# A change to a kernel

A Trainium2 kernel in Tile. Each change is traced through the code before it is run; then its result is given, and at the end why.

## The inputs

The reference program's inputs, by name, type and shape:

~~~text
x: float32 [2, 96, 128, 128]
L0_conv_in_w: float32 [4, 384, 96]
L0_conv_conv_w: float32 [4, 192, 4]
L0_conv_conv_b: float32 [4, 192]
L0_conv_xproj_w: float32 [4, 38, 192]
L0_conv_dt_w: float32 [4, 192, 6]
L0_conv_dt_b: float32 [4, 192]
L0_conv_A_log: float32 [4, 192, 16]
L0_conv_Dp: float32 [4, 192]
L0_conv_outp_w: float32 [4, 96, 192]
L0_conv_fuse_w: float32 [96, 384]
L0_conv_fuse_b: float32 [96]
L0_ffn_W1: float32 [384, 96]
L0_ffn_b1: float32 [384]
L0_ffn_W2: float32 [96, 384]
L0_ffn_b2: float32 [96]
L1_conv_kernel: float32 [96, 96, 3, 3]
L1_ffn_W1: float32 [384, 96]
L1_ffn_b1: float32 [384]
L1_ffn_W2: float32 [96, 384]
L1_ffn_b2: float32 [96]
~~~

## The kernel

This version passes the check below.

~~~python
from contextlib import ExitStack
import numpy as np
import concourse.bass as bass
import concourse.tile as tile
from concourse import mybir
from concourse._compat import with_exitstack
F32 = mybir.dt.float32
F16 = mybir.dt.float16
BF16 = mybir.dt.bfloat16
F8 = mybir.dt.float8e5
AF = mybir.ActivationFunctionType
ALU = mybir.AluOpType
PSUM = bass.MemoryType.PSUM
DRAM = bass.MemoryType.DRAM
NB = 2
C = 96
W = 128
L = W * W
T = 512
NT = L // T
R = T // W
S = 16
RK = 6
DI = 192
HID = 384
PAIRS = ((0, 2), (1, 3))
NG = 3
AHEAD = 3
DTO = 96
@with_exitstack
def tile_metaformer(ctx: ExitStack, tc: tile.TileContext, a: dict, out: bass.AP):
    nc = tc.nc
    cpool = ctx.enter_context(tc.tile_pool(name="const", bufs=1))
    accp = ctx.enter_context(tc.tile_pool(name="accp", bufs=1))
    dpool = ctx.enter_context(tc.tile_pool(name="dram", bufs=2, space=DRAM))
    def const(name, shape):
        t = cpool.tile(list(shape), F32, name=name)
        nc.sync.dma_start(t, a[name])
        return t
    mean_w = cpool.tile([C, C], F32, name="mean_w")
    nc.vector.memset(mean_w, 1.0 / C)
    eps_c = cpool.tile([128, 1], F32, name="eps_c")
    nc.vector.memset(eps_c, 1e-6)
    eps_t = cpool.tile([128, 1], F32, name="eps_t")
    nc.vector.memset(eps_t, 1e-5)
    bcast_w = const("bcast_w", (128, R, C))
    ident = const("ident", (128, 128))
    inz = const("inz", (C, 4, DI))
    convb = const("convb", (128, 2, NG))
    bdw = const("bdw", (128, 2, NG, DTO + 2 * RK))
    cw = const("cw", (128, 2, NG, 2 * S))
    dtw = const("dtw", (2 * RK, 2, NG * 128))
    dtb = const("dtb", (128, 2, NG))
    dskip = const("dskip", (128, 2, NG))
    fuseb = const("fuseb", (C, 1))
    amat = cpool.tile([128, 2, NG, S], F32, name="amat")
    sel = cpool.tile([96, S, 2, 128], BF16, name="sel")
    gmat = cpool.tile([128, 2, NG + 1, C], F32, name="gmat")
    inx = cpool.tile([C, 4, 4, DI], F32, name="inx")
    nc.vector.memset(gmat, 0.0)
    with tc.tile_pool(name="prep", bufs=1) as pp, tc.tile_pool(name="prep_ps", bufs=2, space=PSUM) as pps:
        alog = pp.tile([128, 2, NG, S], F32, name="alog")
        nc.sync.dma_start(alog, a["alog"])
        nc.scalar.activation(alog, alog, AF.Exp)
        nc.vector.tensor_scalar_mul(amat, alog, -1.0)
        onehot = pp.tile([96, 2, S], F32, name="onehot")
        nc.sync.dma_start(onehot, a["onehot"])
        for d in range(2):
            nc.vector.tensor_copy(sel[:, :, d, :], onehot[:, d, :, None].broadcast_to((96, S, 128)))
        inxw = pp.tile([C, 4, DI], F32, name="inxw")
        nc.sync.dma_start(inxw, a["inx"])
        taps = pp.tile([C, 4, 4, DI], F32, name="taps")
        nc.sync.dma_start(taps, a["taps"].broadcast_to((C, 4, 4, DI)))
        for d in range(4):
            nc.vector.tensor_tensor(inx[:, d], taps[:, d], inxw[:, d, None, :].broadcast_to((C, 4, DI)), ALU.mult)
        outw = pp.tile([C, 4, DI], F32, name="outw")
        nc.sync.dma_start(outw, a["outw"])
        fusew = pp.tile([C, 4, C], F32, name="fusew")
        nc.sync.dma_start(fusew, a["fusew"])
        for pi, (da, db) in enumerate(PAIRS):
            pieces = [
                (slice(0, 128), da, 0, 128),
                (slice(0, 64), da, 128, 192),
                (slice(64, 128), db, 0, 64),
                (slice(0, 128), db, 64, 192),
            ]
            for g, (rows, d, lo, hi) in enumerate(pieces):
                ps = pps.tile([128, C], F32, name="ps")
                nc.tensor.matmul(ps[rows, :], outw[:, d, lo:hi], fusew[:, d, :], start=True, stop=True)
                nc.vector.tensor_copy(gmat[rows, pi, g, :], ps[rows, :])
    def layernorm(x, eps, dst, wp, psp, **cast):
        pm = psp.tile([C, T], F32, name="pm", tag="pln", bufs=3)
        nc.tensor.matmul(pm, mean_w, x, start=True, stop=True)
        xm = wp.tile([C, T], F32, name="xm")
        nc.vector.tensor_tensor(xm, x, pm, ALU.subtract)
        sq = wp.tile([C, T], F32, name="sq")
        nc.scalar.activation(sq, xm, AF.Square)
        pv = psp.tile([128, W], F32, name="pv", bufs=1)
        for q in range(R):
            nc.tensor.matmul(
                pv[32 * q : 32 * q + 32, :], mean_w[:, 0:32], sq[:, q * W : (q + 1) * W], start=True, stop=True
            )
        sd = wp.tile([128, W], F32, name="sd")
        nc.scalar.activation(sd, pv, AF.Sqrt, bias=eps)
        nc.vector.reciprocal(sd, sd)
        pr = psp.tile([C, T], F32, name="pr", tag="pln", bufs=3)
        for q in range(R):
            nc.tensor.matmul(pr[:, q * W : (q + 1) * W], bcast_w[:, q, :], sd, start=True, stop=True)
        if len(dst.shape) == 3:
            xm, pr = (v.rearrange("c (h w) -> c h w", w=W) for v in (xm, pr))
        nc.vector.tensor_tensor(dst, xm, pr, ALU.mult, **cast)
    def normalize(b, acc, xnr, xnc):
        blk = 4 * T
        with tc.tile_pool(name="n1", bufs=1) as full, tc.tile_pool(name="n2", bufs=2) as wp, tc.tile_pool(
            name="n_ps", bufs=2, space=PSUM
        ) as psp:
            xn = full.tile([C, L], F32, name="xn")
            for j in range(L // blk):
                sl = bass.ts(j, blk)
                nc.sync.dma_start(acc[:, sl], a["x"][b, :, sl])
            for j in range(L // blk):
                for i in range(4):
                    sl = bass.ds(j * blk + i * T, T)
                    layernorm(acc[:, sl], eps_c[:, 0:1], xn[:, sl], wp, psp)
                sl = bass.ts(j, blk)
                nc.sync.dma_start(xnr[:, sl], xn[:, sl])
            cols = xn.rearrange("c (h w) -> c w h", w=W)
            for j in range(L // blk):
                st = wp.tile([C, blk], F32, name="st")
                half = blk // W // 2
                for i, eng in enumerate((nc.gpsimd.tensor_copy, nc.scalar.copy)):
                    eng(
                        st[:, i * half * W : (i + 1) * half * W].rearrange("c (w h) -> c w h", h=W),
                        cols[:, j * 2 * half + i * half : j * 2 * half + (i + 1) * half, :],
                    )
                nc.sync.dma_start(xnc[:, bass.ts(j, blk)], st)
    def mamba(acc, xnr, xnc):
        with ExitStack() as st:
            pool = lambda n, bufs, **kw: st.enter_context(tc.tile_pool(name=n, bufs=bufs, **kw))
            io, one, two, gen = pool("io", 2), pool("one", 1), pool("two", 2), pool("gen", 6)
            ps_bc, ps_y, ps_m = (pool(n, k, space=PSUM) for n, k in (("ps_bc", 2), ("ps_y", 1), ("ps_m", 3)))
            rows_d = pool("rows_d", 3, space=DRAM)
            hst = one.tile([128, NG, S], F32, name="hst")
            acc_w = acc.rearrange("c (h w) -> c w h", w=W)
            def misc():
                return ps_m.tile([128, T], F32, name="misc")
            def inproj(pi, g, w, src, taps):
                ps = misc()
                for k in taps:
                    se = {"start": k == taps[0], "stop": k == taps[-1]}
                    for d, rows, lo, hi in (
                        ((0, slice(0, 128), 0, 128),),
                        ((0, slice(0, 64), 128, 192), (1, slice(64, 128), 0, 64)),
                        ((1, slice(0, 128), 64, 192),),
                    )[g]:
                        nc.tensor.matmul(ps[rows, :], w(PAIRS[pi][d], k, lo, hi), src[d][:, k : k + T], **se)
                return ps
            def prologue(pi, i, d):
                rev = pi == 1
                lo = L - (i + 1) * T if rev else i * T
                src = []
                for n, dram in (("xa", xnr), ("xb", xnc)):
                    t = io.tile([C, T + 3], F32, name=n)
                    if i == 0:
                        nc.gpsimd.memset(t[:, T : T + 3] if rev else t[:, 0:3], 0.0)
                        nc.sync.dma_start(t[:, 0:T] if rev else t[:, 3 : T + 3], dram[:, lo : lo + T])
                    else:
                        nc.sync.dma_start(t, dram[:, lo : lo + T + 3] if rev else dram[:, lo - 3 : lo + T])
                    src.append(t[:, ::-1] if rev else t)
                yield
                d["xc"], d["sz"], d["dt"], d["dtu"] = [], [], [], []
                ps = []
                for g in range(NG):
                    ps.append(inproj(pi, g, lambda dd, k, lo, hi: inx[:, dd, k, lo:hi], src, (0, 1, 2, 3)))
                    yield
                for g in range(NG):
                    xc = gen.tile([128, T], F32, name="xc")
                    nc.scalar.activation(xc, ps[g], AF.Silu, bias=convb[:, pi, g : g + 1])
                    d["xc"].append(xc)
                for g in range(NG):
                    z = inproj(pi, g, lambda dd, k, lo, hi: inz[:, dd, lo:hi], src, (3,))
                    sz = gen.tile([128, T], F32, name="sz", bufs=5)
                    nc.scalar.activation(sz, z, AF.Silu)
                    d["sz"].append(sz)
                nc.scalar.preload_act_table_set("natural_log_exp_and_others")
                yield
                ps = misc()
                for g in range(NG):
                    nc.tensor.matmul(ps[0 : 2 * S, :], cw[:, pi, g, :], d["xc"][g], start=g == 0, stop=g == NG - 1)
                crow = one.tile([2 * S, T], F32, name="crow")
                nc.scalar.copy(crow, ps[0 : 2 * S, :])
                d["cd"] = rows_d.tile([2 * S, T], F32, name="cd")
                nc.sync.dma_start(d["cd"], crow)
                yield
                ps = misc()
                for g in range(NG):
                    nc.tensor.matmul(ps[0 : DTO + 2 * RK, :], bdw[:, pi, g, :], d["xc"][g], start=g == 0, stop=g == NG - 1)
                parts = two.tile([96, T], BF16, name="parts")
                nc.scalar.copy(parts, ps[0:96, :])
                rest = one.tile([96, T], F32, name="rest")
                nc.vector.tensor_tensor(rest, ps[0:96, :], parts, ALU.subtract)
                dtr = one.tile([2 * RK, T], F32, name="dtr")
                nc.scalar.copy(dtr, ps[DTO : DTO + 2 * RK, :])
                yield
                mid = one.tile([96, T], BF16, name="mid")
                nc.gpsimd.tensor_copy(mid, rest)
                nc.vector.tensor_copy(parts[32:64, :], mid[32:64, :])
                nc.gpsimd.tensor_tensor(parts[64:96, :], rest[64:96, :], mid[64:96, :], ALU.subtract)
                d["parts"] = parts
                yield
                for g in range(NG):
                    ps = misc()
                    nc.tensor.matmul(ps, dtw[:, pi, g * 128 : (g + 1) * 128], dtr, start=True, stop=True)
                    bias = dtb[:, pi, g : g + 1]
                    e = one.tile([128, T], F32, name="e")
                    nc.scalar.activation(e, ps, AF.Abs, bias=bias)
                    dt = gen.tile([128, T], F32, name="dt", bufs=4)
                    nc.scalar.activation(dt, ps, AF.Relu, bias=bias)
                    nc.scalar.activation(e, e, AF.Exp, scale=-1.0)
                    yield
                    q = one.tile([128, T], F32, name="q")
                    nc.vector.tensor_scalar(q, e, 1.0, 1.0, ALU.add, ALU.subtract)
                    ln = one.tile([128, T], F32, name="ln")
                    nc.scalar.activation(ln, e, AF.Ln, bias=1.0)
                    nc.gpsimd.tensor_tensor(q, e, q, ALU.subtract)
                    nc.gpsimd.tensor_tensor(ln, ln, q, ALU.add)
                    nc.gpsimd.tensor_tensor(dt, dt, ln, ALU.add)
                    dtu = gen.tile([128, T], F32, name="dtu", bufs=4)
                    nc.gpsimd.tensor_tensor(dtu, dt, d["xc"][g], ALU.mult)
                    d["dt"].append(dt)
                    d["dtu"].append(dtu)
                    yield
            def c_rows(d, g, s):
                cs = gen.tile([128, 2, T], F32, name="cs", bufs=4)
                for half in range(2) if g == 1 else (slice(None),):
                    rows = slice(half * 64, half * 64 + 64) if g == 1 else half
                    at = s + S * (half if g == 1 else g // 2)
                    n = 64 if g == 1 else 128
                    nc.sync.dma_start(cs[rows], d["cd"][None, at : at + 2, :].broadcast_to((n, 2, T)))
                return cs
            def inputs_of(pi, d, g, s):
                bp = ps_bc.tile([128, 2, T], F32, name="bc")
                for j in range(2):
                    w = sel[:, s + j, :, :].rearrange("k d m -> k (d m)")[:, 64 * g : 64 * g + 128]
                    nc.tensor.matmul(bp[:, j, :], w, d["parts"], start=True, stop=True)
                da = two.tile([128, 2, T], F32, name="da")
                for j in range(2):
                    nc.scalar.activation(da[:, j, :], d["dt"][g], AF.Exp, scale=amat[:, pi, g, s + j : s + j + 1])
                return bp, da
            def scans(i, d, g, s, y, cs, bp, da):
                nc.vector.tensor_tensor(bp, d["dtu"][g][:, None, :].broadcast_to((128, 2, T)), bp, ALU.mult)
                h = two.tile([128, 2, T], F32, name="h")
                for j in range(2):
                    nc.vector.tensor_tensor_scan(
                        h[:, j, :], da[:, j, :], bp[:, j, :],
                        0.0 if i == 0 else hst[:, g, s + j : s + j + 1], ALU.mult, ALU.add,
                    )
                nc.scalar.copy(hst[:, g, s : s + 2], h[:, :, T - 1])
                hc = two.tile([128, 2, T], F32, name="hc")
                nc.gpsimd.tensor_tensor(hc, h, cs, ALU.mult)
                for j in range(2):
                    nc.tensor.matmul(y, ident, hc[:, j, :], start=s + j == 0, stop=s + j == S - 1)
            def finish(pi, i, d, g, y):
                rev = pi == 1
                lo = L - (i + 1) * T if rev else i * T
                t = one.tile([128, T], F32, name=f"yg{g}")
                nc.vector.scalar_tensor_tensor(t, d["xc"][g], dskip[:, pi, g : g + 1], y, ALU.mult, ALU.add)
                nc.gpsimd.tensor_tensor(t, t, d["sz"][g], ALU.mult)
                d["yg"].append(t[:, ::-1] if rev else t)
                yg = d["yg"]
                if g == 1:
                    po = misc()[0:C, :]
                    nc.tensor.matmul(po, gmat[:, pi, 0, :], yg[0], start=True, stop=False)
                    nc.tensor.matmul(po, gmat[:, pi, 1, :], yg[1], start=False, stop=True)
                    dst = acc[:, lo : lo + T]
                    if pi == 0:
                        nc.vector.scalar_tensor_tensor(dst, po, fuseb[:, 0:1], dst, ALU.add, ALU.add)
                    else:
                        nc.vector.tensor_tensor(dst, dst, po, ALU.add)
                elif g == 2:
                    po = misc()[0:C, :]
                    nc.tensor.matmul(po, gmat[:, pi, 2, :], yg[1], start=True, stop=False)
                    nc.tensor.matmul(po, gmat[:, pi, 3, :], yg[2], start=False, stop=True)
                    dst = acc_w[:, lo // W : lo // W + R, :]
                    nc.vector.tensor_tensor(dst, dst, po.rearrange("c (w h) -> c w h", h=W), ALU.add)
            st.enter_context(tc.manual_schedule(engines={mybir.EngineType.Activation}))
            steps = [(pi, i) for pi in range(2) for i in range(NT)]
            units = [(g, s) for g in range(NG) for s in range(0, S, 2)]
            nu = len(units)
            state = [{"yg": []} for _ in steps] + [{}] * 2
            for _ in prologue(*steps[0], state[0]):
                pass
            cs = {k: c_rows(state[0], *units[k]) for k in range(AHEAD)}
            got = inputs_of(steps[0][0], state[0], *units[0])
            for n, (pi, i) in enumerate(steps):
                last = n + 1 == len(steps)
                d, nxt = state[n], state[n + 1]
                ahead = iter(()) if last else prologue(*steps[n + 1], nxt)
                for u, (g, s) in enumerate(units):
                    if s == 0:
                        y = ps_y.tile([128, T], F32, name="y")
                    k = u + AHEAD
                    if k < nu or not last:
                        cs[k] = c_rows(state[n + k // nu], *units[k % nu])
                    if u + 1 < nu:
                        coming = inputs_of(pi, d, *units[u + 1])
                    else:
                        for _ in ahead:
                            pass
                        coming = None if last else inputs_of(steps[n + 1][0], nxt, *units[0])
                    scans(i, d, g, s, y, cs[u], *got)
                    got = coming
                    if s == S - 2:
                        finish(pi, i, d, g, y)
                    if u >= 2:
                        next(ahead, None)
                cs = {k - nu: v for k, v in cs.items() if k >= nu}
    def ffn_and_conv(b, acc):
        with ExitStack() as st:
            pool = lambda n, bufs, **kw: st.enter_context(tc.tile_pool(name=n, bufs=bufs, **kw))
            one, wp = pool("f1", 1), pool("f2", 3)
            psp = pool("f_ps", 2, space=PSUM)
            kw = one.tile([C, 9, C], F32, name="kw")
            nc.sync.dma_start(kw, a["kw"])
            layers = []
            for n in range(2):
                w1f = one.tile([C, HID], F32, name=f"w1f{n}")
                nc.sync.dma_start(w1f, a[f"w1_{n}"])
                w1 = one.tile([C, HID], F8, name=f"w1{n}")
                nc.vector.tensor_copy(w1, w1f, saturate=False)
                w2f = one.tile([128, 3, C], F32, name=f"w2f{n}")
                nc.sync.dma_start(w2f, a[f"w2_{n}"])
                w2 = one.tile([128, 3, C], F8, name=f"w2{n}")
                nc.vector.tensor_copy(w2, w2f, saturate=False)
                bs = []
                for name, rows, cols in ((f"b1_{n}", 128, 3), (f"b2_{n}", C, 1)):
                    bf = one.tile([rows, cols], F32, name=f"f{name}")
                    nc.sync.dma_start(bf, a[name])
                    b8 = one.tile([rows, cols], F8, name=f"q{name}")
                    nc.vector.tensor_copy(b8, bf, saturate=False)
                    bq = one.tile([rows, cols], F32, name=name)
                    nc.vector.tensor_copy(bq, b8)
                    bs.append(bq)
                layers.append((w1, w2, *bs))
            pad = one.tile([C, W + 2, W + 2], F32, name="pad")
            for edge in (pad[:, 0, :], pad[:, W + 1, :], pad[:, :, 0], pad[:, :, W + 1]):
                nc.gpsimd.memset(edge, 0.0)
            def ffn(n, r):
                w1, w2, b1, b2 = layers[n]
                x = acc[:, r * T : (r + 1) * T]
                xq = wp.tile([C, T], F8, name="xq")
                layernorm(x, eps_t[:, 0:1], xq, wp, psp, saturate=False)
                hq = wp.tile([128, 3, T], F8, name="hq")
                for m in range(3):
                    ph = psp.tile([128, T], F32, name="ph")
                    nc.tensor.matmul(ph, w1[:, m * 128 : (m + 1) * 128], xq, start=True, stop=True)
                    h16 = wp.tile([128, T], F16, name="h16")
                    nc.scalar.copy(h16, ph)
                    nc.vector.tensor_scalar(h16, h16, b1[:, m : m + 1], 0.0, ALU.add, ALU.max)
                    nc.vector.tensor_copy(hq[:, m, :], h16, saturate=False)
                po = psp.tile([C, T], F32, name="po")
                for m in range(3):
                    nc.tensor.matmul(po, w2[:, m, :], hq[:, m, :], start=m == 0, stop=m == 2)
                y16 = wp.tile([C, T], F16, name="y16")
                nc.scalar.copy(y16, po)
                nc.vector.tensor_scalar(y16, y16, b2[:, 0:1], None, ALU.add)
                nc.gpsimd.tensor_tensor(x, x, y16, ALU.add)
            for r in range(NT + 1):
                if r < NT:
                    ffn(0, r)
                    layernorm(
                        acc[:, r * T : (r + 1) * T], eps_c[:, 0:1],
                        pad[:, 1 + r * R : 1 + (r + 1) * R, 1 : 1 + W], wp, psp,
                    )
                if r > 0:
                    sl = slice((r - 1) * T, r * T)
                    pc = psp.tile([C, T], F32, name="pc", tag="po")
                    for t in range(9):
                        ky, kx = t // 3, t % 3
                        rows = pad[:, (r - 1) * R + ky : r * R + ky, kx : kx + W]
                        nc.tensor.matmul(pc, kw[:, t, :], rows, start=t == 0, stop=t == 8)
                    nc.vector.tensor_tensor(acc[:, sl], acc[:, sl], pc, ALU.add)
                    ffn(1, r - 1)
                    nc.sync.dma_start(out[b, :, sl], acc[:, sl])
    for b in range(NB):
        acc = accp.tile([C, L], F32, name="acc")
        xnr = dpool.tile([C, L], F32, name="xnr")
        xnc = dpool.tile([C, L], F32, name="xnc")
        normalize(b, acc, xnr, xnc)
        mamba(acc, xnr, xnc)
        ffn_and_conv(b, acc)
def _layout(v):
    f = np.float32
    order = [d for pair in PAIRS for d in pair]
    rows = lambda w: w[order].reshape(2, NG, 128, -1).transpose(2, 0, 1, 3)
    xw = v["L0_conv_xproj_w"]
    bdw = np.zeros((2, 2 * DI, DTO + 2 * RK), f)
    cw = np.zeros((2, 2 * DI, 2 * S), f)
    dtw = np.zeros((2 * RK, 2, 2 * DI), f)
    for pi, pair in enumerate(PAIRS):
        for k, d in enumerate(pair):
            at = slice(k * DI, (k + 1) * DI)
            for copy in range(3):
                to = slice(copy * 32 + k * S, copy * 32 + (k + 1) * S)
                bdw[pi, at, to] = xw[d, RK : RK + S].T
            cw[pi, at, k * S : (k + 1) * S] = xw[d, RK + S :].T
            bdw[pi, at, DTO + k * RK : DTO + (k + 1) * RK] = xw[d, :RK].T
            dtw[k * RK : (k + 1) * RK, pi, at] = v["L0_conv_dt_w"][d].T
    grouped = lambda w: w.reshape(2, NG, 128, -1).transpose(2, 0, 1, 3)
    bcast = np.zeros((128, R, C), f)
    for q in range(R):
        bcast[32 * q, q, :] = 1.0
    out = {
        "x": v["x"].reshape(NB, C, L),
        "bcast_w": bcast,
        "ident": np.eye(128, dtype=f),
        "onehot": np.tile(np.eye(2 * S, dtype=f), (3, 1)).reshape(96, 2, S),
        "inx": v["L0_conv_in_w"][:, :DI].transpose(2, 0, 1),
        "inz": v["L0_conv_in_w"][:, DI:].transpose(2, 0, 1),
        "taps": v["L0_conv_conv_w"].transpose(0, 2, 1)[None],
        "convb": rows(v["L0_conv_conv_b"])[..., 0],
        "bdw": grouped(bdw),
        "cw": grouped(cw),
        "dtw": dtw,
        "dtb": rows(v["L0_conv_dt_b"])[..., 0],
        "alog": rows(v["L0_conv_A_log"]),
        "dskip": rows(v["L0_conv_Dp"])[..., 0],
        "outw": v["L0_conv_outp_w"].transpose(1, 0, 2),
        "fusew": v["L0_conv_fuse_w"].reshape(C, 4, C).transpose(2, 1, 0),
        "fuseb": v["L0_conv_fuse_b"].reshape(C, 1),
        "kw": v["L1_conv_kernel"].transpose(1, 2, 3, 0).reshape(C, 9, C),
    }
    for n in range(2):
        p = f"L{n}_ffn_"
        out[f"w1_{n}"] = v[p + "W1"].T
        out[f"b1_{n}"] = v[p + "b1"].reshape(3, 128).T
        out[f"w2_{n}"] = v[p + "W2"].T.reshape(3, 128, C).transpose(1, 0, 2)
        out[f"b2_{n}"] = v[p + "b2"].reshape(C, 1)
    return {k: np.ascontiguousarray(w) for k, w in out.items()}
def kernel(**inputs):
    import concourse.bacc as bacc
    from concourse.bass_utils import run_bass_kernel_spmd as run
    nc = bacc.Bacc("TRN2", target_bir_lowering=False, num_devices=1)
    arrays, args = {}, {}
    for name, w in _layout({k: np.asarray(w) for k, w in inputs.items()}).items():
        arrays[f"in_{name}_dram"] = w
        args[name] = nc.dram_tensor(f"in_{name}_dram", w.shape, mybir.dt.from_np(w.dtype), kind="ExternalInput").ap()
    out = nc.dram_tensor("out_0_dram", (NB, C, L), F32, kind="ExternalOutput").ap()
    with tile.TileContext(nc) as tc:
        tile_metaformer(tc, args, out)
    r = run(nc, [arrays], core_ids=[0])
    return r.results[0]["out_0_dram"].reshape(NB, C, W, W)
~~~

## The check

Each version is built for the chip and then run in the instruction-level simulator with its race detector on. The run must end, and the outputs must be finite and agree with the reference within bounds. A version can fail by a data race, a semaphore race, a deadlock, NaN or inf, wrong values, a read of memory that it has not written, or a refusal by the build. The simulator fills memory that was never written with NaN and refuses most reads of bytes that still belong to an earlier tile. Tile gives a tile its slot at its first write; tiles of one tag take their slots in the order in which the code first writes them, while other ready work may be reordered; a deadlock over slots is found when the kernel is built. The race detector takes semaphore waits and drains, with what follows from them, as order. Queue order serves between TensorE's matmuls and transposes, except in the row-tile case below; on another engine it does not order a compute instruction's write after an earlier compute instruction's read, whatever the distance. It also counts as data races, when nothing orders them, two engines on one PSUM bank and 32-partition quadrant, reads included; two matmuls from different row tiles of one tiling mode into one bank and quadrant; and two Pool instructions in which different Q7 cores both read or both write the same 16 partitions, the cores being counted from each operand's start partition. A wait on an engine's compute instruction covers its earlier compute instructions. Most reads of SBUF or PSUM bytes last written under another tensor's name are refused, padding included.

## Change 1, to the kernel above

~~~diff
--- before.py
+++ after.py
@@ -1,4 +1,5 @@
 from contextlib import ExitStack
+from functools import partial
 import numpy as np
 import concourse.bass as bass
 import concourse.tile as tile
@@ -25,8 +26,9 @@
 HID = 384
 PAIRS = ((0, 2), (1, 3))
 NG = 3
-AHEAD = 3
-DTO = 96
+AHEAD = 2
+BCO = 32
+NBC = 4 * S
 @with_exitstack
 def tile_metaformer(ctx: ExitStack, tc: tile.TileContext, a: dict, out: bass.AP):
     nc = tc.nc
@@ -47,14 +49,12 @@
     ident = const("ident", (128, 128))
     inz = const("inz", (C, 4, DI))
     convb = const("convb", (128, 2, NG))
-    bdw = const("bdw", (128, 2, NG, DTO + 2 * RK))
-    cw = const("cw", (128, 2, NG, 2 * S))
+    bcw = const("bcw", (128, 2, NG, BCO + NBC))
     dtw = const("dtw", (2 * RK, 2, NG * 128))
     dtb = const("dtb", (128, 2, NG))
     dskip = const("dskip", (128, 2, NG))
     fuseb = const("fuseb", (C, 1))
     amat = cpool.tile([128, 2, NG, S], F32, name="amat")
-    sel = cpool.tile([96, S, 2, 128], BF16, name="sel")
     gmat = cpool.tile([128, 2, NG + 1, C], F32, name="gmat")
     inx = cpool.tile([C, 4, 4, DI], F32, name="inx")
     nc.vector.memset(gmat, 0.0)
@@ -63,10 +63,6 @@
         nc.sync.dma_start(alog, a["alog"])
         nc.scalar.activation(alog, alog, AF.Exp)
         nc.vector.tensor_scalar_mul(amat, alog, -1.0)
-        onehot = pp.tile([96, 2, S], F32, name="onehot")
-        nc.sync.dma_start(onehot, a["onehot"])
-        for d in range(2):
-            nc.vector.tensor_copy(sel[:, :, d, :], onehot[:, d, :, None].broadcast_to((96, S, 128)))
         inxw = pp.tile([C, 4, DI], F32, name="inxw")
         nc.sync.dma_start(inxw, a["inx"])
         taps = pp.tile([C, 4, 4, DI], F32, name="taps")
@@ -138,7 +134,7 @@
         with ExitStack() as st:
             pool = lambda n, bufs, **kw: st.enter_context(tc.tile_pool(name=n, bufs=bufs, **kw))
             io, one, two, gen = pool("io", 2), pool("one", 1), pool("two", 2), pool("gen", 6)
-            ps_bc, ps_y, ps_m = (pool(n, k, space=PSUM) for n, k in (("ps_bc", 2), ("ps_y", 1), ("ps_m", 3)))
+            ps_b, ps_y, ps_m = (pool(n, k, space=PSUM) for n, k in (("ps_b", 1), ("ps_y", 2), ("ps_m", 4)))
             rows_d = pool("rows_d", 3, space=DRAM)
             hst = one.tile([128, NG, S], F32, name="hst")
             acc_w = acc.rearrange("c (h w) -> c w h", w=W)
@@ -186,27 +182,12 @@
                 yield
                 ps = misc()
                 for g in range(NG):
-                    nc.tensor.matmul(ps[0 : 2 * S, :], cw[:, pi, g, :], d["xc"][g], start=g == 0, stop=g == NG - 1)
-                crow = one.tile([2 * S, T], F32, name="crow")
-                nc.scalar.copy(crow, ps[0 : 2 * S, :])
-                d["cd"] = rows_d.tile([2 * S, T], F32, name="cd")
-                nc.sync.dma_start(d["cd"], crow)
-                yield
-                ps = misc()
-                for g in range(NG):
-                    nc.tensor.matmul(ps[0 : DTO + 2 * RK, :], bdw[:, pi, g, :], d["xc"][g], start=g == 0, stop=g == NG - 1)
-                parts = two.tile([96, T], BF16, name="parts")
-                nc.scalar.copy(parts, ps[0:96, :])
-                rest = one.tile([96, T], F32, name="rest")
-                nc.vector.tensor_tensor(rest, ps[0:96, :], parts, ALU.subtract)
-                dtr = one.tile([2 * RK, T], F32, name="dtr")
-                nc.scalar.copy(dtr, ps[DTO : DTO + 2 * RK, :])
-                yield
-                mid = one.tile([96, T], BF16, name="mid")
-                nc.gpsimd.tensor_copy(mid, rest)
-                nc.vector.tensor_copy(parts[32:64, :], mid[32:64, :])
-                nc.gpsimd.tensor_tensor(parts[64:96, :], rest[64:96, :], mid[64:96, :], ALU.subtract)
-                d["parts"] = parts
+                    nc.tensor.matmul(ps[0 : BCO + NBC, :], bcw[:, pi, g, :], d["xc"][g], start=g == 0, stop=g == NG - 1)
+                rows = two.tile([BCO + NBC, T], F32, name="rows")
+                nc.scalar.copy(rows, ps[0 : BCO + NBC, :])
+                d["bcd"] = rows_d.tile([NBC, T], F32, name="bcd")
+                nc.sync.dma_start(d["bcd"], rows[BCO:, :])
+                dtr = rows[0 : 2 * RK, :]
                 yield
                 for g in range(NG):
                     ps = misc()
@@ -230,34 +211,33 @@
                     d["dt"].append(dt)
                     d["dtu"].append(dtu)
                     yield
-            def c_rows(d, g, s):
-                cs = gen.tile([128, 2, T], F32, name="cs", bufs=4)
+            def bc_rows(d, g, s):
+                bc = gen.tile([128, 2, 2, T], F32, name="bc", bufs=4)
                 for half in range(2) if g == 1 else (slice(None),):
                     rows = slice(half * 64, half * 64 + 64) if g == 1 else half
-                    at = s + S * (half if g == 1 else g // 2)
+                    at = 2 * (s + S * (half if g == 1 else g // 2))
                     n = 64 if g == 1 else 128
-                    nc.sync.dma_start(cs[rows], d["cd"][None, at : at + 2, :].broadcast_to((n, 2, T)))
-                return cs
-            def inputs_of(pi, d, g, s):
-                bp = ps_bc.tile([128, 2, T], F32, name="bc")
-                for j in range(2):
-                    w = sel[:, s + j, :, :].rearrange("k d m -> k (d m)")[:, 64 * g : 64 * g + 128]
-                    nc.tensor.matmul(bp[:, j, :], w, d["parts"], start=True, stop=True)
-                da = two.tile([128, 2, T], F32, name="da")
+                    src = d["bcd"][None, at : at + 4, :].broadcast_to((n, 4, T))
+                    nc.sync.dma_start(bc[rows].rearrange("p s k t -> p (s k) t"), src)
+                return bc
+            def decay(pi, d, g, s):
+                da = gen.tile([128, 2, T], F32, name="da", bufs=4)
                 for j in range(2):
                     nc.scalar.activation(da[:, j, :], d["dt"][g], AF.Exp, scale=amat[:, pi, g, s + j : s + j + 1])
-                return bp, da
-            def scans(i, d, g, s, y, cs, bp, da):
-                nc.vector.tensor_tensor(bp, d["dtu"][g][:, None, :].broadcast_to((128, 2, T)), bp, ALU.mult)
-                h = two.tile([128, 2, T], F32, name="h")
+                return da
+            def scans(i, d, g, s, bc, da):
+                bp = ps_b.tile([128, 2, T], F32, name="bp")
+                nc.vector.tensor_tensor(bp, d["dtu"][g][:, None, :].broadcast_to((128, 2, T)), bc[:, :, 0, :], ALU.mult)
                 for j in range(2):
                     nc.vector.tensor_tensor_scan(
-                        h[:, j, :], da[:, j, :], bp[:, j, :],
+                        da[:, j, :], da[:, j, :], bp[:, j, :],
                         0.0 if i == 0 else hst[:, g, s + j : s + j + 1], ALU.mult, ALU.add,
                     )
-                nc.scalar.copy(hst[:, g, s : s + 2], h[:, :, T - 1])
-                hc = two.tile([128, 2, T], F32, name="hc")
-                nc.gpsimd.tensor_tensor(hc, h, cs, ALU.mult)
+                nc.scalar.copy(hst[:, g, s : s + 2], da[:, :, T - 1])
+                hc = bc[:, :, 1, :]
+                nc.gpsimd.tensor_tensor(hc, da, hc, ALU.mult)
+                return hc
+            def sums(s, y, hc):
                 for j in range(2):
                     nc.tensor.matmul(y, ident, hc[:, j, :], start=s + j == 0, stop=s + j == S - 1)
             def finish(pi, i, d, g, y):
@@ -290,8 +270,9 @@
             state = [{"yg": []} for _ in steps] + [{}] * 2
             for _ in prologue(*steps[0], state[0]):
                 pass
-            cs = {k: c_rows(state[0], *units[k]) for k in range(AHEAD)}
-            got = inputs_of(steps[0][0], state[0], *units[0])
+            bc = {k: bc_rows(state[0], *units[k]) for k in range(AHEAD)}
+            da = {k: decay(steps[0][0], state[0], *units[k]) for k in range(2)}
+            late = []
             for n, (pi, i) in enumerate(steps):
                 last = n + 1 == len(steps)
                 d, nxt = state[n], state[n + 1]
@@ -299,22 +280,26 @@
                 for u, (g, s) in enumerate(units):
                     if s == 0:
                         y = ps_y.tile([128, T], F32, name="y")
+                    if u == nu - AHEAD:
+                        for _ in ahead:
+                            pass
                     k = u + AHEAD
                     if k < nu or not last:
-                        cs[k] = c_rows(state[n + k // nu], *units[k % nu])
-                    if u + 1 < nu:
-                        coming = inputs_of(pi, d, *units[u + 1])
-                    else:
-                        for _ in ahead:
-                            pass
-                        coming = None if last else inputs_of(steps[n + 1][0], nxt, *units[0])
-                    scans(i, d, g, s, y, cs[u], *got)
-                    got = coming
+                        bc[k] = bc_rows(state[n + k // nu], *units[k % nu])
+                    k = u + 2
+                    if k < nu or not last:
+                        da[k] = decay(steps[n + k // nu][0], state[n + k // nu], *units[k % nu])
+                    hc = scans(i, d, g, s, bc.pop(u), da.pop(u))
+                    for f in late:
+                        f()
+                    late = [partial(sums, s, y, hc)]
                     if s == S - 2:
-                        finish(pi, i, d, g, y)
-                    if u >= 2:
+                        late.append(partial(finish, pi, i, d, g, y))
+                    if u >= 1:
                         next(ahead, None)
-                cs = {k - nu: v for k, v in cs.items() if k >= nu}
+                bc, da = ({k - nu: v for k, v in m.items()} for m in (bc, da))
+            for f in late:
+                f()
     def ffn_and_conv(b, acc):
         with ExitStack() as st:
             pool = lambda n, bufs, **kw: st.enter_context(tc.tile_pool(name=n, bufs=bufs, **kw))
@@ -394,17 +379,15 @@
     order = [d for pair in PAIRS for d in pair]
     rows = lambda w: w[order].reshape(2, NG, 128, -1).transpose(2, 0, 1, 3)
     xw = v["L0_conv_xproj_w"]
-    bdw = np.zeros((2, 2 * DI, DTO + 2 * RK), f)
-    cw = np.zeros((2, 2 * DI, 2 * S), f)
+    bcw = np.zeros((2, 2 * DI, BCO + NBC), f)
     dtw = np.zeros((2 * RK, 2, 2 * DI), f)
     for pi, pair in enumerate(PAIRS):
         for k, d in enumerate(pair):
             at = slice(k * DI, (k + 1) * DI)
-            for copy in range(3):
-                to = slice(copy * 32 + k * S, copy * 32 + (k + 1) * S)
-                bdw[pi, at, to] = xw[d, RK : RK + S].T
-            cw[pi, at, k * S : (k + 1) * S] = xw[d, RK + S :].T
-            bdw[pi, at, DTO + k * RK : DTO + (k + 1) * RK] = xw[d, :RK].T
+            for j in range(2):
+                to = slice(BCO + k * 2 * S + j, BCO + (k + 1) * 2 * S, 2)
+                bcw[pi, at, to] = xw[d, RK + j * S : RK + (j + 1) * S].T
+            bcw[pi, at, k * RK : (k + 1) * RK] = xw[d, :RK].T
             dtw[k * RK : (k + 1) * RK, pi, at] = v["L0_conv_dt_w"][d].T
     grouped = lambda w: w.reshape(2, NG, 128, -1).transpose(2, 0, 1, 3)
     bcast = np.zeros((128, R, C), f)
@@ -414,13 +397,11 @@
         "x": v["x"].reshape(NB, C, L),
         "bcast_w": bcast,
         "ident": np.eye(128, dtype=f),
-        "onehot": np.tile(np.eye(2 * S, dtype=f), (3, 1)).reshape(96, 2, S),
         "inx": v["L0_conv_in_w"][:, :DI].transpose(2, 0, 1),
         "inz": v["L0_conv_in_w"][:, DI:].transpose(2, 0, 1),
         "taps": v["L0_conv_conv_w"].transpose(0, 2, 1)[None],
         "convb": rows(v["L0_conv_conv_b"])[..., 0],
-        "bdw": grouped(bdw),
-        "cw": grouped(cw),
+        "bcw": grouped(bcw),
         "dtw": dtw,
         "dtb": rows(v["L0_conv_dt_b"])[..., 0],
         "alog": rows(v["L0_conv_A_log"]),
~~~

### Trace

1. The diff, hunk by hunk.
 - Constants: `AHEAD` goes 3 to 2; `BCO = 32` and `NBC = 64` are new. `partial` is imported.
 - `bdw` and `cw` merge into `bcw` (128,2,3,96). `sel` and `onehot` go.
 - PSUM pools become `ps_b` 1, `ps_y` 2, `ps_m` 4.
 - Prologue: one matmul group of 96 rows, a `rows` tile (tag in `two`), a DRAM tile `bcd` of 64 rows, and `dtr` as a slice of `rows`. The `parts/rest/mid` chain goes, and two `yield`s go with it.
 - `c_rows` becomes `bc_rows`: tag `bc`, 4 slots of [128,2,2,512].
 - `inputs_of` becomes `decay`: tag `da`, now 4 slots.
 - `scans` makes `bp` in PSUM, scans in place into `da`, and multiplies in place into `bc[:, :, 1, :]`. `sums` is split off.
 - Main loop: `decay` runs two units ahead. `late` defers `sums` and `finish` by one unit. The prologue drain moves to `u == 22`, and stepping starts at `u >= 1`.
 - `_layout`: `bcw` has B and C rows interleaved.

2. Space. `bp` is 4 KiB per partition, so 2 banks × 1; `y` takes 2 and `misc` 4, which makes 8 banks and fits. In SBUF, `bc` adds 32 KiB, `da` 16 and `rows` 4. Gone are `cs` 16, the old `da`, `h` and `hc` 24, `parts` 2, `crow/rest/dtr/mid` 7 and `sel` 8. The total shrinks.

3. Layout. B of state s, direction k lands in column `32 + 32k + 2s`, and C in the next one. `rows[BCO:, :]` drops 32, so `bcd` row 2(s+16k)+j holds it. `bc_rows` reads 4 rows from `2 * (s + S * ...)`: B_s, C_s, B_{s+1}, C_{s+1}, which matches `"p s k t -> p (s k) t"`. For g = 1, half 0 takes direction 0 and half 1 takes direction 1; g//2 gives 0 and 1 for the others. `dtr` sits on partitions 0–11, matching `dtw`. The values agree.

4. Operands. `bp` is a 4-byte VectorE write into PSUM from two SBUF inputs, both starting at partition 0. The scan has one PSUM tensor input. The Pool multiply touches SBUF only. Writing `da` over its own input at equal addresses is a one-element-at-a-time recurrence, so each element is read before it is replaced. All of this is legal by the printed rules.

5. Does `late` outlive its slots? At unit u, `bc_rows(u+2)` takes the slot of u−2. `sums(u-2)` was issued in iteration u−1, so four `bc` slots suffice. `partial` binds s, y, hc, g and d by value. The last `late` list is run after the loop. `y` has 2 slots, and a new group's first matmul comes after the older group's `finish`. Nothing is lost here.

6. The prologue's new pace. Its yields are: #1 loads; #2–#4 `inproj`; #5 `xc`, `sz`; #6 `rows`; then two per g. The segment holding `dt`'s first write (the `Relu`) is #7 for g = 0, #9 for g = 1, #11 for g = 2. `if u >= 1: next(ahead, None)` runs segment #k at the end of iteration u = k. So the three `dt` writes of the next step come at u = 7, 9 and 11.

7. Before the change there were eight segments before g = 0's end of setup (`cw`, `bdw` and `mid` each yielded), so `dt` came at #9, #11, #13. Stepping began at u = 2, giving u = 10, 12, 14. `inputs_of(u + 1)` for unit 15 was issued in iteration 14, ahead of `next`.

8. Are four `dt` slots (`bufs=4`) still enough? Call the current step's tiles D0, D1, D2 and the next step's E0, E1, E2.
 - E0 takes the free fourth slot at u = 7.
 - E1 at u = 9 needs D0. Its last readers are `decay` of units 0–7, and `decay(7)` was issued in iteration 5, so it closes.
 - E2 at u = 11 needs D1, since D1, D2, E0 and E1 fill all four. D1's last readers are `decay` of units 8–15 (g = 1). Iteration 11 issues `k = 13`. Units 14 and 15 come in iterations 12 and 13, after E2's `Relu` in code order.

9. Can the later reads of D1 go ahead of that `Relu`? Both are ScalarE `activation`s, and the pool body opens with `tc.manual_schedule(engines={mybir.EngineType.Activation})`, whose name says that ScalarE keeps the written order. That function's body is not printed. Under that order, E2's `Relu` waits for D1's release, D1's release waits for `decay(14)` and `decay(15)`, and those stand behind the `Relu` on a strict FIFO queue, as the Trainium skill's PSUM page describes ScalarE's. No other tile can free a slot: D2 is needed through unit 23, and E0 and E1 belong to the next step. The cycle is closed, and it arises in the first step (n = 0) already.

10. Other tags at the new pace. `sz` has 5 slots, so the third next-step `sz` at u = 5 needs `finish` of g = 0. That needs `decay(7)`, issued earlier in iteration 5, and then only VectorE, Pool, TensorE and DMA work, so ScalarE may stall there but is released. `dtu`'s third write at segment #12 is on Pool, which is outside the manual set, and its D1 counterpart is read until unit 15; Pool work may be reordered around it. `xc` has 6 slots, and the step before last was finished in unit 0. `da` reuse at u+2 waits on unit u−2, whose `hst` copy on ScalarE precedes it.

11. Weighing. The layout, operands, PSUM and deferred sums hold. The certain fault is the `dt` slot cycle: removing two yields and starting one unit sooner moved E2's write from iteration 14 to 11, while `decay` moved only one unit earlier. The remaining uncertainty is the unseen meaning of `manual_schedule`. The forecast is a deadlock over slots, found as the kernel is built.

Verdict before the run: it deadlocks (chance of passing: 8 in 100).

### Result

The version deadlocked.

~~~text
DeadlockException: Deadlock detected!
Tile acc_33133 (needed by I-33146, InstDMACopy from kernel.py::116) is waiting for a slot of tag 'acc' (without tag= or offset=, a tile's tag is its name) of pool 'accp' (bufs=1); all of that tag's slots are held by acc_139.
Tile dt_1232 (needed by I-1233, InstActivation from kernel.py::199) is waiting for a slot of tag 'dt' (without tag= or offset=, a tile's tag is its name) of pool 'gen' (bufs=4); all of that tag's slots are held by dt_1140, dt_1188, dt_942, dt_958.
Tile bp_1290 (needed by I-1291, InstTensorTensor from kernel.py::230) is waiting for a slot of tag 'bp' (without tag= or offset=, a tile's tag is its name) of pool 'ps_b' (bufs=1); all of that tag's slots are held by bp_1277.
Tile bc_1299 (needed by I-1300, InstDMACopy from kernel.py::221) is waiting for a slot of tag 'bc' (without tag= or offset=, a tile's tag is its name) of pool 'gen' (bufs=4); all of that tag's slots are held by bc_1235, bc_1258, bc_1272, bc_1285.
Tile xa_2322 (needed by I-2323, InstDMACopy from kernel.py::164) is waiting for a slot of tag 'xa' (without tag= or offset=, a tile's tag is its name) of pool 'io' (bufs=2); all of that tag's slots are held by xa_1444, xa_1883.
Tile xb_2324 (needed by I-2325, InstDMACopy from kernel.py::164) is waiting for a slot of tag 'xb' (without tag= or offset=, a tile's tag is its name) of pool 'io' (bufs=2); all of that tag's slots are held by xb_1446, xb_1885.
If the tiles on a line above must be live at the same time, raise bufs= for their tag or give some of them another tag.
  line 430, in kernel: with tile.TileContext(nc) as tc:
~~~

## Trying a fix

Steps 8 and 9 found it. The line for `dt_1232`, needed by I-1233, is E2's `Relu`; its four holders in `gen` (`bufs=4`) match D1, D2, E0 and E1. A fifth slot lets E2 take D0's place and keeps the change's pace.

~~~diff
--- before.py
+++ after.py
@@ -196,5 +196,5 @@
                     e = one.tile([128, T], F32, name="e")
                     nc.scalar.activation(e, ps, AF.Abs, bias=bias)
-                    dt = gen.tile([128, T], F32, name="dt", bufs=4)
+                    dt = gen.tile([128, T], F32, name="dt", bufs=5)
                     nc.scalar.activation(dt, ps, AF.Relu, bias=bias)
                     nc.scalar.activation(e, e, AF.Exp, scale=-1.0)
~~~

With five slots E2 at u = 11 reuses D0, whose last `decay` was issued in iteration 5, so no ScalarE work waits on later ScalarE work. `dtu` may keep four, since nothing that its Pool write holds up feeds unit 15. The slot costs 2 KiB per partition, about 203 KiB of roughly 208 in all. Remaining risk: a race or refusal that the deadlock hid. Chance of passing: 84 in 100.

The patched version passed the check.

The pass bears out the count of one missing `dt` slot and shows that five slots fit in SBUF together with the rest; the patched version was not run on a chip. The patch cures the fault for the check and adds no order. It gives up 2 KiB per partition and no part of the change. By the code, `if u >= 3` would be another place, with E2 at u = 13 behind `decay(15)`; no run tested it.

## Why change 1 failed

A tile keeps its slot until its readers are done, and a write that waits for that slot must not stand ahead of one of those readers, or of work that such a reader needs, on an engine whose order is kept. The first half comes from Tile and the message, the second from the name `manual_schedule` in the code. Before the change the next step wrote `dt` at u = 10, 12 and 14, with `inputs_of` for unit 15 issued in iteration 14 before `next`.

On a chip. The build stops while the instructions are being ordered, so no program exists and nothing reaches a chip.

The trace in hindsight. Step 8 decided it; step 9 closed the cycle through ScalarE's order. Step 9 rested on `manual_schedule`, whose body is not printed; the message supports the reading, since the named waiter is an activation on `dt`. The suspicions of step 10 about `sz`, `dtu`, `xc` and `da` stay closed: none of these tags is listed, and the patched version keeps all their slot counts. The layout, in-place scan and deferred sums of steps 3 to 5 are also in the patched version, so its pass settles them for the check.

To carry over. When a change removes yields or starts a pipelined prologue sooner, recount for each shared tag the unit in which the next step's write falls and the unit in which the old tile's last reader is issued, above all on an engine whose order is fixed by `manual_schedule`.
